# Interpolation hats of the dense path moved from the scalar engine to the vector engine, with the per-engine schedules renumbered

A Trainium2 kernel in raw Bass, reviewed for correctness before it was run.

## The reference

~~~python
import numpy as np
import jax
import jax.numpy as jnp
def _softmax(x, axis=-1):
    return jax.nn.softmax(x, axis=axis)
def _gelu(x):
    return jax.nn.gelu(x, approximate=True)
def _silu(x):
    return jax.nn.silu(x)
def _sigmoid(x):
    return jax.nn.sigmoid(x)
def _layernorm(x, axis=-1, eps=1e-05):
    m = jnp.mean(x, axis=axis, keepdims=True)
    v = jnp.var(x, axis=axis, keepdims=True)
    return (x - m) / jnp.sqrt(v + eps)
def _scatter_add(tgt, idx, src, axis=0):
    return tgt.at[idx].add(src)
def _segment_sum(src, seg, n):
    return jax.ops.segment_sum(src, seg, n)
kernel_name = 'mk_audio_tower_d1_tok_audfeat512_r4_ddf76b'
def setup_inputs(seed: int=0):
    np.random.seed(seed)
    _w = jnp.asarray
    def _rec_inputs():
        import jax
        import jax.numpy as jnp
        _rk = jax.random.key(seed)
        x = -0.00042137 + 0.99996 * jax.random.normal(jax.random.fold_in(_rk, 1), (128, 750, 64), jnp.float32)
        return x
    x = _rec_inputs()
    def _L0_tok_setup():
        import jax, jax.numpy as jnp
        import numpy as np
        import math
        B, L, C_IN = (64, 792, 64)
        D_MODEL, K = (128, 16)
        W = L // K
        def _positional(S, d, dtype):
            pos = jnp.arange(S, dtype=jnp.float32)[:, None]
            div = jnp.exp(jnp.arange(0, d, 2, dtype=jnp.float32) * (-math.log(10000.0) / d))
            pe = jnp.zeros((S, d), jnp.float32)
            pe = pe.at[:, 0::2].set(jnp.sin(pos * div))
            pe = pe.at[:, 1::2].set(jnp.cos(pos * div))
            return pe.astype(dtype)
        def _gather_cols(xt, idx, L_):
            b, c = (xt.shape[0], xt.shape[1])
            valid = (idx >= 0) & (idx < L_)
            idxc = jnp.clip(idx, 0, L_ - 1).reshape(b, 1, -1)
            g = jnp.take_along_axis(xt, jnp.broadcast_to(idxc, (b, c, idxc.shape[-1])), axis=2)
            g = g.reshape(b, c, idx.shape[1], idx.shape[2])
            return jnp.where(valid[:, None], g, 0.0)
        key = jax.random.key(seed)
        ks = jax.random.split(key, 6)
        fan_in = C_IN * K
        std = math.sqrt(2.0 / (1 + 0.01 ** 2) / fan_in)
        return {'x': jax.random.normal(ks[0], (B, L, C_IN), jnp.float32), 'w_off': jax.random.normal(ks[1], (2 * K, C_IN, K), jnp.float32) * std, 'b_off': jax.random.normal(ks[2], (2 * K,), jnp.float32) * 0.02, 'w_def': jax.random.normal(ks[3], (D_MODEL, C_IN, K), jnp.float32) * std, 'b_def': jax.random.normal(ks[4], (D_MODEL,), jnp.float32) * 0.02, 'cls_token': jax.random.normal(ks[5], (1, 1, D_MODEL), jnp.float32)}
    _L0_tok_all = _L0_tok_setup()
    _L0_tok_in = {k: v for k, v in _L0_tok_all.items() if k in ('w_off', 'b_off', 'w_def', 'b_def', 'cls_token')}
    del _L0_tok_all
    def _L0_attn_setup():
        import jax, jax.numpy as jnp
        import numpy as np
        B, S, E, H = (4, 256, 128, 16)
        key = jax.random.key(seed)
        ks = jax.random.split(key, 6)
        return {'x': jax.random.normal(ks[0], (B, S, E), dtype=jnp.float32), 'Wq': jax.random.normal(ks[1], (E, E), dtype=jnp.float32) * E ** (-0.5), 'Wk': jax.random.normal(ks[2], (E, E), dtype=jnp.float32) * E ** (-0.5), 'Wv': jax.random.normal(ks[3], (E, E), dtype=jnp.float32) * E ** (-0.5), 'W1': jax.random.normal(ks[4], (H, 2 * E), dtype=jnp.float32) * (2 * E) ** (-0.5), 'b1': jnp.zeros((H,), dtype=jnp.float32), 'W2': jax.random.normal(ks[5], (1, H), dtype=jnp.float32) * H ** (-0.5), 'b2': jnp.zeros((1,), dtype=jnp.float32)}
    _L0_attn_all = _L0_attn_setup()
    _L0_attn_in = {k: v for k, v in _L0_attn_all.items() if k in ('Wq', 'Wk', 'Wv', 'W1', 'b1', 'W2', 'b2')}
    del _L0_attn_all
    def _L0_ffn_setup():
        import jax, jax.numpy as jnp
        import numpy as np
        B, S, H, E, K, DF, SH = (8, 1024, 128, 8, 2, 128, 128)
        key = jax.random.key(seed)
        ks = jax.random.split(key, 10)
        n = lambda i, shape, sc: jax.random.normal(ks[i], shape, jnp.float32) * sc
        return {'hidden_states': n(0, (B, S, H), 1.0), 'gate_w': n(1, (E, H), 0.05), 'w1': n(2, (E, H, DF), 0.05), 'b1': n(3, (E, DF), 0.01), 'w2': n(4, (E, DF, H), 0.05), 'b2': n(5, (E, H), 0.01), 'sw1': n(6, (H, SH), 0.05), 'sb1': n(7, (SH,), 0.01), 'sw2': n(8, (SH, H), 0.05), 'sb2': n(9, (H,), 0.01)}
    _L0_ffn_all = _L0_ffn_setup()
    _L0_ffn_in = {k: v for k, v in _L0_ffn_all.items() if k in ('gate_w', 'w1', 'b1', 'w2', 'b2', 'sw1', 'sb1', 'sw2', 'sb2')}
    del _L0_ffn_all
    return {'x': x, 'L0_tok_w_off': _L0_tok_in['w_off'], 'L0_tok_b_off': _L0_tok_in['b_off'], 'L0_tok_w_def': _L0_tok_in['w_def'], 'L0_tok_b_def': _L0_tok_in['b_def'], 'L0_tok_cls_token': _L0_tok_in['cls_token'], 'L0_attn_Wq': _L0_attn_in['Wq'], 'L0_attn_Wk': _L0_attn_in['Wk'], 'L0_attn_Wv': _L0_attn_in['Wv'], 'L0_attn_W1': _L0_attn_in['W1'], 'L0_attn_b1': _L0_attn_in['b1'], 'L0_attn_W2': _L0_attn_in['W2'], 'L0_attn_b2': _L0_attn_in['b2'], 'L0_ffn_gate_w': _L0_ffn_in['gate_w'], 'L0_ffn_w1': _L0_ffn_in['w1'], 'L0_ffn_b1': _L0_ffn_in['b1'], 'L0_ffn_w2': _L0_ffn_in['w2'], 'L0_ffn_b2': _L0_ffn_in['b2'], 'L0_ffn_sw1': _L0_ffn_in['sw1'], 'L0_ffn_sb1': _L0_ffn_in['sb1'], 'L0_ffn_sw2': _L0_ffn_in['sw2'], 'L0_ffn_sb2': _L0_ffn_in['sb2']}
def reference(x, L0_tok_w_off, L0_tok_b_off, L0_tok_w_def, L0_tok_b_def, L0_tok_cls_token, L0_attn_Wq, L0_attn_Wk, L0_attn_Wv, L0_attn_W1, L0_attn_b1, L0_attn_W2, L0_attn_b2, L0_ffn_gate_w, L0_ffn_w1, L0_ffn_b1, L0_ffn_w2, L0_ffn_b2, L0_ffn_sw1, L0_ffn_sb1, L0_ffn_sw2, L0_ffn_sb2):
    import jax
    import jax.numpy as jnp
    def _L0_tok_ref(x, w_off, b_off, w_def, b_def, cls_token):
        import jax, jax.numpy as jnp
        import numpy as np
        import math
        B, L, C_IN = (64, 792, 64)
        D_MODEL, K = (128, 16)
        W = L // K
        def _positional(S, d, dtype):
            pos = jnp.arange(S, dtype=jnp.float32)[:, None]
            div = jnp.exp(jnp.arange(0, d, 2, dtype=jnp.float32) * (-math.log(10000.0) / d))
            pe = jnp.zeros((S, d), jnp.float32)
            pe = pe.at[:, 0::2].set(jnp.sin(pos * div))
            pe = pe.at[:, 1::2].set(jnp.cos(pos * div))
            return pe.astype(dtype)
        def _gather_cols(xt, idx, L_):
            b, c = (xt.shape[0], xt.shape[1])
            valid = (idx >= 0) & (idx < L_)
            idxc = jnp.clip(idx, 0, L_ - 1).reshape(b, 1, -1)
            g = jnp.take_along_axis(xt, jnp.broadcast_to(idxc, (b, c, idxc.shape[-1])), axis=2)
            g = g.reshape(b, c, idx.shape[1], idx.shape[2])
            return jnp.where(valid[:, None], g, 0.0)
        b, l, c = x.shape
        w = l // K
        xr = x[:, :w * K, :].reshape(b, w, K, c)
        off = jnp.einsum('bwkc,ock->bow', xr, w_off) + b_off[None, :, None]
        dy = off[:, 0::2]
        dx = off[:, 1::2]
        base = (jnp.arange(w)[None, :] * K + jnp.arange(K)[:, None]).astype(x.dtype)
        px = base[None] + dx
        x0 = jnp.floor(px)
        frac = px - x0
        x0i = x0.astype(jnp.int32)
        xt = x.transpose(0, 2, 1)
        v0 = _gather_cols(xt, x0i, l)
        v1 = _gather_cols(xt, x0i + 1, l)
        wy = jnp.maximum(0.0, 1.0 - jnp.abs(dy))
        val = wy[:, None] * ((1.0 - frac)[:, None] * v0 + frac[:, None] * v1)
        out = jnp.einsum('bckw,dck->bwd', val, w_def) + b_def
        tok = jnp.concatenate([jnp.broadcast_to(cls_token, (b, 1, D_MODEL)), out], axis=1)
        pe = _positional(w + 1, D_MODEL, tok.dtype)
        return tok + pe[None]
    def _L0_attn_ref(x, Wq, Wk, Wv, W1, b1, W2, b2):
        import jax, jax.numpy as jnp
        import numpy as np
        B, S, E, H = (4, 256, 128, 16)
        embed_dim = x.shape[-1]
        Q = jnp.einsum('bse,oe->bso', x, Wq)
        K = jnp.einsum('bse,oe->bso', x, Wk)
        V = jnp.einsum('bse,oe->bso', x, Wv)
        scores = jnp.einsum('bqe,bke->bqk', Q, K) / jnp.sqrt(jnp.float32(embed_dim))
        W1q, W1k = (W1[:, :embed_dim], W1[:, embed_dim:])
        hq = jnp.einsum('bqe,he->bqh', Q, W1q)
        hk = jnp.einsum('bke,he->bkh', K, W1k)
        hid = jnp.tanh(hq[:, :, None, :] + hk[:, None, :, :] + b1)
        est = jnp.einsum('bqkh,h->bqk', hid, W2[0]) + b2[0]
        attn = jax.nn.softmax(scores + est, axis=-1)
        return jnp.einsum('bqk,bke->bqe', attn, V)
    def _L0_ffn_ref(hidden_states, gate_w, w1, b1, w2, b2, sw1, sb1, sw2, sb2):
        import jax, jax.numpy as jnp
        import numpy as np
        B, S, H, E, K, DF, SH = (8, 1024, 128, 8, 2, 128, 128)
        x = hidden_states
        xf = x.reshape(-1, x.shape[-1])
        T = xf.shape[0]
        scores = jax.nn.softmax(xf @ gate_w.T, axis=-1)
        topk_w, topk_i = jax.lax.top_k(scores, K)
        topk_w = topk_w / (topk_w.sum(-1, keepdims=True) + 1e-20)
        combine = jnp.zeros((T, E), xf.dtype).at[jnp.arange(T)[:, None], topk_i].add(topk_w)
        h1 = jax.nn.relu(jnp.einsum('th,ehf->tef', xf, w1) + b1)
        eo = jnp.einsum('tef,efh->teh', h1, w2) + b2
        y = jnp.einsum('te,teh->th', combine, eo)
        shared = jax.nn.relu(xf @ sw1 + sb1) @ sw2 + sb2
        return (y + shared).reshape(x.shape)
    h = _L0_tok_ref(x, L0_tok_w_off, L0_tok_b_off, L0_tok_w_def, L0_tok_b_def, L0_tok_cls_token)
    h = h + _L0_attn_ref(_layernorm(h, axis=-1), L0_attn_Wq, L0_attn_Wk, L0_attn_Wv, L0_attn_W1, L0_attn_b1, L0_attn_W2, L0_attn_b2)
    h = h + _L0_ffn_ref(_layernorm(h, axis=-1), L0_ffn_gate_w, L0_ffn_w1, L0_ffn_b1, L0_ffn_w2, L0_ffn_b2, L0_ffn_sw1, L0_ffn_sb1, L0_ffn_sw2, L0_ffn_sb2)
    return h
_drawn_inputs = setup_inputs
def setup_inputs(seed=0):
    import zlib
    import numpy as np
    out = dict(_drawn_inputs(seed))
    spreads = {'L0_attn_b1': (0.0, 0.8)}
    factors = {'L0_ffn_b1': 21.913, 'L0_ffn_b2': 8.0, 'L0_ffn_sb1': 8.0, 'L0_ffn_sb2': 5.523}
    for name, (base, spread) in spreads.items():
        noise = np.random.default_rng([zlib.crc32(name.encode()), seed]).standard_normal(out[name].shape)
        drawn = base * np.exp(spread * noise) if base else spread * noise
        out[name] = jnp.asarray(drawn.astype(out[name].dtype))
    for name, factor in factors.items():
        out[name] = (out[name] * factor).astype(out[name].dtype)
    return out
~~~

## The kernel before

This version passed the check below.

Parts that the change does not touch are left out, as marked.

~~~python
import concourse.bass as bass
from concourse import mybir
from contextlib import ExitStack
B, L, C = 128, 750, 64
K = 16
W = L // K
D = 128
S = W + 1
NB = 8
GB = 6
UNITS = B // NB
FULLER = (0, 2, 4, 6, 8, 10, 12)
LP = 768
WP = LP // K
NG = 4
BP = NB // 2
GP = GB // 2
WG = WP // 16
NBLK = BP * WG
GBLK = GP * WG
XCOLS = 32 * NBLK
GCOLS = 32 * GBLK
TOK = GCOLS + 2 * W
COLS = NB * S
KP = K // 2
CH = LP // 128
HW = W * NG
RCOLS = 32 * WG
H = 16
E = 8
RT = 94
RN = COLS // RT
TB = -(-RT // 32)
OBLK = -(-COLS // 32)
OLAST = COLS - 32 * (OBLK - 1)
QG = 6
QH = 4 * QG
EPS = 1e-5
ROUND = 8388608.0
TINY = 2.0 ** -126
PACKS = {
# ... lines 42 to 48 left out
FIRST = ("near", "place")
AHEAD = {"m": 0, "e": 0, "r": -1, "f": -2, "g": -2, "d": -2, "c": 1, "b": 1, "n": 1, "h": 2, "k": 1, "j": 2, "a": 3, "p": 3,
         "q": 3, "y": 3, "z": 2, "x": 4, "w": -1}
SHIFTED = {
    "tensor": {"n0": 2, "m0": 1},
    "vector": {"n0": 2, "g0": -1, "n1": 2, "m1": 1, "r7": 0, "g1": -1, "r8": 0, "m2": 1, "g2": -1, "m3": 1, "g3": -1, "m4": 1, "r10": 0, "g4": -1, "r11": 0, "n2": 2, "r12": 0, "r6": 0, "c0": 2, "c1": 2, "c2": 2, "r13": 0},
    "scalar": {"m0": 1, "r6": 0},
    "sync": {"e0": 1, "e1": 1, "e2": 1},
}
ORDER = {
    "tensor": ("fs m1 r7 n1 f0 r8 ds d8 m2 r9 f1 m3 n2 r10 m4 f2 n3 d0 m5 m51 f3 n4 m52 d1 r11 n5 f4 "
               "d2 f5 r12 d3 n6 n7 f6 b3 d4 f7 a3 d5 a4 d6 d7 m0 n0").split(),
    "scalar": ("k0 fs r7 k1 f0 k2 r9 f1 m3 k3 k4 m41 m4 f2 k6 m5 m51 k8 f3 m52 f4 k10 f5 h0 r12 "
               "h1 h2 f6 h3 f7 a3 r6 a4 m0").split(),
    "vector": ("n3 g5 r14 b3 g6 r6 g7 a4 d8 r7 c0 m1 r8 n0 m2 g0 c1 m3 g1 m4 j0 r10 g2 n1 j1 c2 g3 j2 n2 r11 j3 g4 r12 r13").split(),
    "sync": ("y0 w0 p0 q0 x0 z0 e0 e1 e2 d9").split(),
}
ORDERS = {
    -3: {**ORDER, "sync": ("y0 x0 p0 q0").split()},
    -2: {**ORDER, "scalar": ("a3 a4 h0 h1 h2 h3").split(), "sync": ("z0 x0 y0 p0 q0").split()},
}
def wait(eng, sem, n):
    if isinstance(n, int) and n <= 0:
        return
    eng.wait_ge(sem, n)
class Chain:
    def __init__(self, eng, sem):
        self.eng, self.sem, self.n = eng, sem, 0
    def __call__(self, ins):
        ins.then_inc(self.sem, 1)
        self.n += 1
        self.eng.wait_ge(self.sem, self.n)
def audio_tower(nc, x, turned, consts, pw, est, shares, out):
    fp32, bf16, i32 = mybir.dt.float32, mybir.dt.bfloat16, mybir.dt.int32
    ALU, ACT, AX = mybir.AluOpType, mybir.ActivationFunctionType, mybir.AxisListType
    ctx = ExitStack()
    with ctx:
        def sb(name, shape, dt=fp32):
            return ctx.enter_context(nc.sbuf_tensor(name, shape, dt))
        def sem(name):
            return ctx.enter_context(nc.semaphore(name))
        TH = sb("TH", [128, S, S])
# ... lines 91 to 113 left out
        XT = sb("XT", [128, KP, XCOLS])
# ... lines 115 to 124 left out
        G = [sb(f"G{p}", [128, GBLK * 4, 2 * C]) for p in range(2)]
        VAL = sb("VAL", [128, WG * 4, C])
        VT = sb("VT", [128, KP, GCOLS + 2 * W])
        PXB = [sb(f"PXB{p}", [128, NG * WP * 8]) for p in range(2)]
        WYB = [sb(f"WYB{p}", [128, WP * 8]) for p in range(2)]
        XN = [sb(f"XN{p}", [128, 2, CH * C]) for p in range(2)]
        HT = [sb(f"HT{p}", [128, CH // 2, NG, HW]) for p in range(2)]
        h0 = [sb(f"h0{p}", [128, NB, S]) for p in range(2)]
        SQHC = sb("SQHC", [128, 2 * COLS])
        SQ = [SQHC[:, 0:COLS], sb("SQ1", [128, COLS])[:, :]]
        HC = [SQHC[:, COLS:2 * COLS], sb("HC1", [128, COLS])[:, :]]
        EST = SQHC[:, 0:2 * QG * S].rearrange("p (a n) -> p a n", a=2)
        Z = sb("Z", [128, NB, 64])
        XNE = sb("XNE", [128, 2, CH * C])
        PXE = sb("PXE", [128, NG * WP * 8])
        WYE = sb("WYE", [128, WP * 8])
# ... lines 141 to 146 left out
        Y = sb("Y", [128, NB, S])
        V = sb("V", [128, NB // 2, 128])
        hq = sb("hq", [128, S])
        SC = sb("SC", [S, NB, 64])
# ... lines 151 to 153 left out
        PT = sb("PT", [128, NB // 2, 2 * S])
# ... lines 155 to 168 left out
        CB = sb("CB", [128, E, COLS])
        HS = sb("HS", [128, COLS])
        HE = [sb(f"HE{i}", [128, COLS]) for i in range(4)]
        GE = [sb(f"GE{i}", [128, COLS]) for i in range(4)]
        OUTS = [sb(f"OUTS{p}", [128, COLS]) for p in range(2)]
        bank = [ctx.enter_context(nc.psum_tensor(f"bank{i}", [128, 512], fp32)) for i in range(8)]
        awp = bank[1][:, 384:384 + GBLK * 8].rearrange("p (k s) -> p k s", s=2)
        HCB, LNB = (6, 5), (7, 5)
        def cols(t):
            return bank[t][:, 0:COLS]
        const_in, zeroed, psum_zeroed, setup_psum, setup_mats, dve_consts = (
            sem(n) for n in ("const_in", "zeroed", "psum_zeroed", "setup_psum", "setup_mats", "dve_consts"))
        xnx_in, pxx_in, wyx_in = (sem(n) for n in ("xnx_in", "pxx_in", "wyx_in"))
        first_in, experts_in = sem("first_in"), sem("experts_in")
        est_full, est_ready, est_out, est_in = sem("est_full"), sem("est_ready"), sem("est_out"), sem("est_in")
        x_first, x_in = sem("x_first"), sem("x_in")
        gathered = [[sem(f"gathered{p}{j}") for j in range(GP)] for p in range(2)]
        xn_in, px_in, wy_in, out_done = ([sem(f"{n}{p}") for p in range(2)] for n in ("xn_in", "px_in", "wy_in", "out_done"))
        pw_out = sem("pw_out")
        off_full, off_ready, ot_full, ot_read, idx_ready, pw_ready, rest_ready, e_ready = (
            sem(n) for n in ("off_full", "off_ready", "ot_full", "ot_read", "idx_ready", "pw_ready", "rest_ready", "e_ready"))
        nw_abs, e_abs = sem("nw_abs"), sem("e_abs")
        rowx_ready, roww_abs = sem("rowx_ready"), sem("roww_abs")
        off_first, off_first_ready, ot_first, ot_first_read, idx_first = (
            sem(n) for n in ("off_first", "off_first_ready", "ot_first", "ot_first_read", "idx_first"))
        g_free, vt_ready, tok_full, h0_ready = (sem(n) for n in ("g_free", "vt_ready", "tok_full", "h0_ready"))
        abs_ready, hat_ready, ramp_ready, dense_full, dense_read = (
            sem(n) for n in ("abs_ready", "hat_ready", "ramp_ready", "dense_full", "dense_read"))
        hc_full, sq_ready, hc_ready, var_full, diag_ready, rstd_full, z_ready = (
            [sem(f"{n}{i}") for i in range(2)] for n in ("hc_full", "sq_ready", "hc_ready", "var_full", "diag_ready", "rstd_full", "z_ready"))
        hqk_full, y_full, y_ready, v_full, v_ready, add_ready, th_ready = (
            sem(n) for n in ("hqk_full", "y_full", "y_ready", "v_full", "v_ready", "add_ready", "th_ready"))
        s_full, sc_ready, exp_ready, p_ready, pt_full, pt_ready, av_full, h1_ready = (
            sem(n) for n in ("s_full", "sc_ready", "exp_ready", "p_ready", "pt_full",
                             "pt_ready", "av_full", "h1_ready"))
        gl_full, lg_ready, gexp_ready, c_ready, share_out = (
            sem(n) for n in ("gl_full", "lg_ready", "gexp_ready", "c_ready", "share_out"))
        share_in = [sem(f"share_in{i}") for i in range(2)]
        up_full, he_ready, ge_ready, down_done, bias_done, h2_ready = (
            sem(n) for n in ("up_full", "he_ready", "ge_ready", "down_done", "bias_done", "h2_ready"))
        passed = sem("passed")
        dve_chain, act_chain = sem("dve_chain"), sem("act_chain")
        def fuller_before(u):
            return sum(f < u for f in FULLER)
        def dense_before(u):
            return 2 * u + 2 * fuller_before(u)
        def later(u):
            return WG if u == 0 else 0
        def up_bank(u, k):
            return 2 + (9 * u + k) % 2
        def steps(engine, pieces, first, last):
            for s in range(first, last):
                for name in ORDERS.get(s, ORDER)[engine]:
                    u = s + SHIFTED[engine].get(name, AHEAD[name[0]])
                    if name in pieces and 0 <= u < UNITS:
# ... lines 224 to 226 left out
        def _(sp):
# ... lines 228 to 233 left out
            def write_positions(m, h):
                u = 2 * m + h
                sp.wait_ge(pw_ready, u + 1)
                for r, t in ((1, rowx), (0, roww)):
                    q = 32 * (1 - r) + 8
                    first = 0 if u in FULLER else 1
                    dst = pw[u, r].rearrange("e (t c) -> t e c", t=K)
                    sp.dma_start(dst[:, first:2, :], t[q:q + K, first:2, :]).then_inc(pw_out, 16)
            def spread_positions(m, h):
                u = 2 * m + h
# ... lines 244 to 246 left out
                for g in range(NG):
                    sp.dma_start(WYB[h][32 * g:32 * g + 32, :], wy[g].broadcast_to([32, WP * 8])).then_inc(wy_in[h], 16)
            def load_rows(m, h):
                u = 2 * m + h
                if not (isinstance(m, int) and m == 0):
                    sp.wait_ge(dense_read, dense_before(u - 1))
                sp.dma_start(XN[h][:, :, :], x[bass.ds(NB * u + GB, 2), :].rearrange(
                    "b (p n) -> p b n", p=128)).then_inc(xn_in[h], 16)
            def load_extra(m, h):
# ... lines 256 to 259 left out
                if fuller_before(u):
                    sp.wait_ge(dense_read, dense_before(FULLER[fuller_before(u) - 1] + 1))
                sp.dma_start(XNE[:, :, :], x[NB * u + GB - 2:NB * u + GB, :].rearrange(
                    "b (p n) -> p b n", p=128)).then_inc(xnx_in, 16)
                sp.dma_start(PXE[:, :], pw[bass.ds(u, 1), 1, 0].broadcast_to([128, NG * WP * 8])).then_inc(pxx_in, 16)
                wy = pw[bass.ds(u, 1), 0, 0].rearrange("a (g n) -> g a n", g=NG)
                for g in range(NG):
                    sp.dma_start(WYE[32 * g:32 * g + 32, :], wy[g].broadcast_to([32, WP * 8])).then_inc(wyx_in, 16)
            def spread_shares(m, h):
                u = 2 * m + h
# ... lines 270 to 278 left out
            def write_estimate(a):
                def piece(m, h):
                    u = 2 * m + h
                    sp.wait_ge(est_ready, 2 * u + a + 1)
                    dst = est[bass.ds(u, 1), a].rearrange("u g p k -> p (u g) k")
                    sp.dma_start(dst, EST[0:128:4, a, :].rearrange("p (g k) -> p g k", k=S)).then_inc(est_out, 16)
                return piece
            def read_estimate(m, h):
# ... lines 287 to 334 left out
        def _(act):
# ... lines 336 to 338 left out
            def offsets_out(m, h):
# ... lines 340 to 343 left out
                c = 32 * later(u)
                act.activation(off4[:, c:XCOLS], bank[0][:, c:XCOLS], ACT.Identity, bias=cs["boff"][:, 0:1]).then_inc(off_ready, 1)
            def first_offsets_out():
                act.wait_ge(off_first, 1)
                act.activation(off4[:, 0:32 * WG], bank[5][:, 0:32 * WG], ACT.Identity,
                               bias=cs["boff"][:, 0:1]).then_inc(off_first_ready, 1)
            def row_hats(m, h):
                u = 2 * m + h
# ... lines 352 to 360 left out
                act.wait_ge(roww_abs, u + 1)
                act.activation(roww[:, first:2, :], roww[:, first:2, :], ACT.Relu, bias=1.0, scale=-1.0).then_inc(pw_ready, 1)
                for i in range(2):
                    act.activation(e01[h][:, :, :, i], rest[:, :, :], ACT.Abs, bias=float(i)).then_inc(e_abs, 1)
                act.wait_ge(e_abs, 2 * u + 2)
                e = e01[h][:, :, :, :].rearrange("p t n s -> p (t n s)")
                act.activation(e, e, ACT.Relu, bias=1.0, scale=-1.0).then_inc(e_ready, 1)
            def hats(b, half):
                def distances(m, h):
                    u = 2 * m + h
                    if b >= 2 and u not in FULLER:
                        return
                    n = 2 * (dense_before(u) + b) + half
                    src, bb = (PXB[h][:, :], b) if b < 2 else (PXE[:, :], b - 2)
                    if b == 0 and half == 0:
                        act.wait_ge(px_in[h], 16 * (m + 1))
                    if b == 2 and half == 0:
                        act.wait_ge(pxx_in, 16 * (fuller_before(u) + 1))
                    wait(act, dense_full, n - 1)
                    for c in range(CH // 2):
                        act.activation(HT[half][:, c, :, :].rearrange("p g (n w) -> p g n w", n=4),
                                       src.rearrange("p (g n w i) -> p i g n w", g=NG, n=4, i=2)[:, bb, :, :, 0:W],
                                       ACT.Abs, bias=cs["lneg"][:, 3 * half + c:3 * half + c + 1]).then_inc(abs_ready, 1)
                def values(m, h):
                    u = 2 * m + h
                    act.wait_ge(abs_ready, 3 * (2 * (dense_before(u) + b) + half + 1))
                    rows_ = HT[half][:, :, :, :].rearrange("p c g n -> p (c g n)")
                    act.activation(rows_, rows_, ACT.Relu, bias=1.0, scale=-1.0).then_inc(hat_ready, 1)
                return distances, values
            def squares(ln):
                def piece(m, h):
                    act.wait_ge(hc_full[ln], 2 * m + h + 1)
                    act.activation(SQ[ln], cols(HCB[ln]), ACT.Square).then_inc(sq_ready[ln], 1)
                    act.activation(HC[ln], cols(HCB[ln]), ACT.Copy).then_inc(hc_ready[ln], 1)
                return piece
            def value_rows(m, h):
                u = 2 * m + h
                act.wait_ge(v_full, u + 1)
                wait(act, av_full, u)
                act.activation(V[:, :, :], bank[7][:, :].rearrange("p (b n) -> p b n", n=128), ACT.Copy).then_inc(v_ready, 1)
            def hidden_tanh(u, half):
                act.wait_ge(add_ready, 2 * u + half + 1)
                q0, q1 = (0, QH) if half == 0 else (QH, S)
                act.activation(TH[:, q0:q1, :], TH[:, q0:q1, :], ACT.Tanh).then_inc(th_ready, 1)
            def m3(m, h):
                u = 2 * m + h
                act.wait_ge(y_full, u + 1)
                act.activation(Y[:, :, :].rearrange("p b s -> p (b s)"), cols(7), ACT.Copy).then_inc(y_ready, 1)
            def m4(m, h):
                u = 2 * m + h
                hidden_tanh(u, 0)
            def m5(m, h):
                hidden_tanh(2 * m + h, 1)
            def estimates(a):
# ... lines 415 to 418 left out
            def m6(m, h):
                act.wait_ge(sc_ready, 2 * m + h + 1)
                for b in range(NB):
                    ins = act.activation(SC[:, b, 0:S], SC[:, b, 0:S], ACT.Exp, bias=smx[:, b:b + 1],
                                         accum_out=ssum[:, b:b + 1])
                ins.then_inc(exp_ready, 1)
            def m7(m, h):
                act.wait_ge(pt_full, 2 * m + h + 1)
                for i in range(2):
                    ins = act.activation(PT[64 * i:64 * i + 64, :, S * i:S * i + S],
                                         bank[5][64 * i:64 * i + 64, 0:NB // 2 * S].rearrange("p (b s) -> p b s", s=S), ACT.Copy)
                ins.then_inc(pt_ready, 1)
            def m12(m, h):
                act.wait_ge(lg_ready, 2 * m + h + 1)
                act.activation(eg[:, :, :], lg[:, :, :], ACT.Exp).then_inc(gexp_ready, 1)
            def shared_hidden(m, h):
                u = 2 * m + h
                act.wait_ge(up_full, 9 * u + 1)
                wait(act, down_done, 9 * u - 8)
                act.activation(HS[:, 0:COLS], cols(up_bank(u, 0)), ACT.Relu, bias=cs["fb1"][:, E:E + 1]).then_inc(he_ready, 1)
            def hidden(e):
                def piece(m, h):
                    u = 2 * m + h
                    act.wait_ge(up_full, 9 * u + e + 2)
                    wait(act, ge_ready, 8 * u + e - 3)
                    act.activation(HE[e % 4][:, :], cols(up_bank(u, e + 1)), ACT.Relu, bias=cs["fb1"][:, e:e + 1]).then_inc(he_ready, 1)
                return piece
            act.wait_ge(zeroed, 8)
            act.activation(tables[:, :], mean1[:, :], ACT.Copy)
            act.wait_ge(psum_zeroed, 1)
            act.wait_ge(first_in, 16 * len(FIRST))
            pieces = {"m0": squares(0), "m3": m3, "m41": value_rows, "m4": m4, "m5": m5, "m51": estimates(0), "m52": estimates(1),
                      "r6": m6, "r7": m7, "r9": squares(1), "r12": m12,
                      "fs": shared_hidden, "a3": offsets_out, "a4": row_hats}
            pieces.update({f"{'hkkk'[b]}{4 * max(b - 1, 0) + 2 * half + i}": hats(b, half)[i]
                           for b in range(4) for half in range(2) for i in range(2) if i == 0 or b < 2})
            pieces.update({f"f{e}": hidden(e) for e in range(E)})
            first_offsets_out()
            steps("scalar", pieces, -3, -2)
            steps("scalar", pieces, -2, 0)
            act.wait_ge(psum_zeroed, 8)
            act.wait_ge(setup_psum, 3)
            act.activation(scoreB[:, :], bank[2][:, 0:128], ACT.Copy, scale=float(D) ** -0.5).then_inc(setup_mats, 1)
            act.wait_ge(zeroed, 8)
            for qk in range(2):
                for par in range(2):
                    act.activation(w1pad[:, qk, par, H * par:H * par + H], bank[3 + qk][:, 0:H], ACT.Copy).then_inc(setup_mats, 1)
            steps("scalar", pieces, 0, UNITS + 2)
        @block.vector
        def _(dve):
            chain = Chain(dve, dve_chain)
# ... lines 470 to 490 left out
            def places(u, a, z, placed, rested):
# ... lines 492 to 500 left out
                if rested:
                    ins.then_inc(rested, 1)
                else:
                    chain(ins)
# ... lines 505 to 509 left out
            def rstd(ln):
                def piece(m, h):
# ... lines 512 to 522 left out
                    dve.tensor_tensor(diag[ln][:, :, :], ident[0:RT, 0:RT].unsqueeze(1).broadcast_to([RT, RN, RT]),
                                      ry[:, :].unsqueeze(2).broadcast_to([RT, RN, RT]), ALU.mult).then_inc(diag_ready[ln], 1)
                return piece
            def normalize(ln):
                def piece(m, h):
                    dve.wait_ge(rstd_full[ln], 2 * m + h + 1)
                    dve.wait_ge(hc_ready[ln], 2 * m + h + 1)
                    if ln:
                        dve.tensor_tensor(Z2[h][:, :], HC[1], cols(5), ALU.mult).then_inc(z_ready[1], 1)
                    else:
                        dve.tensor_tensor(Z[:, :, 0:S], HC[0].rearrange("p (b s) -> p b s", b=NB),
                                          cols(7).rearrange("p (b s) -> p b s", b=NB), ALU.mult).then_inc(z_ready[0], 1)
                return piece
            def combine(bp):
                def piece(m, h):
                    u = 2 * m + h
                    if bp == GP - 1 and u in FULLER:
                        return
                    if bp == 0:
                        dve.wait_ge(e_ready, u + 1)
                        chain(dve.tensor_tensor(awp.rearrange("p (t n) s -> p t n s", n=4), e01[h][:, :, :, :],
                                                nw[h][:, :, :].unsqueeze(3).broadcast_to([128, GBLK, 4, 2]), ALU.mult))
                    skipped = sum(f <= u and f % 2 == h for f in FULLER) if bp == GP - 1 else 0
                    dve.wait_ge(gathered[h][bp], 16 * 4 * WG * (m + 1 - skipped))
                    k0 = 4 * WG * bp
                    n = 4 * WG
                    pairs = G[h][:, k0:k0 + n, :].rearrange("p k (s c) -> p k s c", s=2)
                    chain(dve.tensor_tensor(pairs, pairs, awp[:, k0:k0 + n, :].unsqueeze(3).broadcast_to([128, n, 2, C]), ALU.mult))
                    dve.tensor_tensor(VAL[:, :, :], pairs[:, :, 0, :], pairs[:, :, 1, :], ALU.add).then_inc(g_free, 1)
                    dve.wait_ge(g_free, GP * u + bp + 1)
                    if bp == 0:
                        wait(dve, tok_full, u)
                    dve.transpose(VT[:, :, 96 * bp:96 * bp + 96].rearrange("p q (t i) -> p t q i", i=32),
                                  VAL[:, :, :].rearrange("p (t n) (c i) -> p t (n c) i", t=WG, i=32)).then_inc(vt_ready, 1)
                return piece
            def ramps(b, half):
                def piece(m, h):
                    u = 2 * m + h
                    if u not in FULLER:
                        return
                    dve.wait_ge(abs_ready, 3 * (2 * (dense_before(u) + b) + half + 1))
                    rows_ = HT[half][:, :, :, :].rearrange("p c g n -> p (c g n)")
                    dve.tensor_scalar(rows_, rows_, 1.0, 0.0, ALU.subtract, ALU.min).then_inc(ramp_ready, 1)
                return piece
            def dense_out(b):
                def piece(m, h):
                    u = 2 * m + h
                    if b >= 2 and u not in FULLER:
                        return
                    dve.wait_ge(dense_full, 2 * (dense_before(u) + b + 1))
                    got = bank[0][:, 0:2 * HW].rearrange("p (c n w) -> p c n w", c=2, n=4)
                    if b < 2:
                        dve.wait_ge(wy_in[h], 16 * NG * (m + 1))
                        dst = VT[:, :, GCOLS + W * b:GCOLS + W * b + W].rearrange("p (n c) w -> p c n w", c=2)
                        src = WYB[h][:, :]
                    else:
                        dve.wait_ge(wyx_in, 16 * NG * (fuller_before(u) + 1))
                        dst = VT[:, :, GCOLS - 96:GCOLS].rearrange("p (n c) (w i) -> p c n i w", c=2, i=2)[:, :, :, b - 2, 0:W]
                        src = WYE[:, :]
                    wait(dve, tok_full, u)
                    wy = src.rearrange("p (n w i) -> p i n w", n=4, i=2)[:, b % 2, :, 0:W]
                    for c in range(2):
                        if b < 2:
                            ins = dve.tensor_tensor(dst[:, c], got[:, c], wy, ALU.mult)
                        else:
                            ins = dve.scalar_tensor_tensor(dst[:, c], got[:, c], -1.0, wy, ALU.mult, ALU.mult)
                    ins.then_inc(dense_read, 1)
                    if b == 3:
                        dve.wait_ge(dense_read, dense_before(u + 1))
                        dve.sem_inc(g_free, 1)
                        dve.sem_inc(vt_ready, 1)
                return piece
            def b3(m, h):
                dve.wait_ge(tok_full, 2 * m + h + 1)
                got = bank[0][:, 0:GCOLS].rearrange("p (a w i) -> p a i w", a=GP, i=2)
                dst = h0[h][:, 0:GB, 1:S].rearrange("p (a i) w -> p a i w", i=2)
                for a in range(GP):
                    dve.tensor_tensor(dst[:, a], got[:, a, :, 0:W], pe_b[:, 1:S].unsqueeze(1).broadcast_to([128, 2, W]), ALU.add)
                dve.tensor_tensor(h0[h][:, GB:NB, 1:S], bank[0][:, GCOLS:TOK].rearrange("p (b w) -> p b w", b=2),
                                  pe_b[:, 1:S].unsqueeze(1).broadcast_to([128, 2, W]), ALU.add).then_inc(h0_ready, 1)
            def m3(m, h):
                dve.wait_ge(hqk_full, 2 * m + h + 1)
                chain(dve.tensor_scalar(hq[:, :], bank[6][:, 0:S], cs["b1h"][:, 0:1], None, ALU.add))
                pair_sums(0)
            def pair_sums(half):
                q0, q1 = (0, QH) if half == 0 else (QH, S)
                dve.tensor_tensor(TH[:, q0:q1, :], hq[:, q0:q1].unsqueeze(2).broadcast_to([128, q1 - q0, S]),
                                  bank[6][:, S:2 * S].unsqueeze(1).broadcast_to([128, q1 - q0, S]), ALU.add).then_inc(add_ready, 1)
            def m4(m, h):
                pair_sums(1)
            def m6(m, h):
# ... lines 614 to 616 left out
                chain(dve.scalar_tensor_tensor(SC[:, :, 0:S], sc, cs["b2col"][0:S, 0:1], SC[:, :, 0:S], ALU.add, ALU.add))
                dve.tensor_reduce(smx[:, :], SC[:, :, 0:S], AX.X, ALU.max, negate=True).then_inc(sc_ready, 1)
            def m7(m, h):
                dve.wait_ge(exp_ready, 2 * m + h + 1)
                chain(dve.reciprocal(sinv[:, :], ssum[:, :]))
                dve.tensor_tensor(SC[:, :, 0:S], SC[:, :, 0:S], sinv[:, :].unsqueeze(2).broadcast_to([S, NB, S]),
                                  ALU.mult).then_inc(p_ready, 1)
            def m8(m, h):
                dve.wait_ge(av_full, 2 * m + h + 1)
                dve.tensor_tensor(h1[h][:, :], cols(5), h0[h][:, :, :].rearrange("p b s -> p (b s)"), ALU.add).then_inc(h1_ready, 1)
            def m12(m, h):
                u = 2 * m + h
# ... lines 629 to 631 left out
                dve.tensor_tensor(lg[:, :, :], glT[:, :, 0:E], gmx[:, :].unsqueeze(2).broadcast_to([128, TB, E]),
                                  ALU.subtract).then_inc(lg_ready, 1)
            def m13(m, h):
                other = lg[:, :, :].unsqueeze(2).broadcast_to([128, TB, E, E])
# ... lines 636 to 641 left out
            def m14(m, h):
                dve.wait_ge(gexp_ready, 2 * m + h + 1)
                chain(dve.scalar_tensor_tensor(gp[:, :, :], rank[:, :, :], 2.0, eg[:, :, :], ALU.is_lt, ALU.mult))
                chain(dve.reduce_sum(gall[:, :], eg[:, :, :], AX.X))
                chain(dve.reduce_sum(gsum[:, :], gp[:, :, :], AX.X))
                chain(dve.scalar_tensor_tensor(gsum[:, :], gall[:, :], 1e-20, gsum[:, :], ALU.mult, ALU.add))
                chain(dve.reciprocal(ginv[:, :], gsum[:, :]))
                chain(dve.tensor_tensor(cw[:, :, 0:E], gp[:, :, :], ginv[:, :].unsqueeze(2).broadcast_to([128, TB, E]), ALU.mult))
                wait(dve, share_out, 16 * RN * (2 * m + h - 1))
                wait(dve, bias_done, 2 * m + h - 1)
                dve.transpose(cwT[h][:, :], cw[:, :, :].rearrange("p t e -> p (t e)")).then_inc(c_ready, 1)
            def weighted(e):
                def piece(m, h):
                    u = 2 * m + h
                    dve.wait_ge(he_ready, 9 * u + e + 2)
                    dve.wait_ge(share_in[e // 4], 16 * (u + 1))
                    wait(dve, down_done, 9 * u + e - (2 if e >= 4 else 3))
                    dve.tensor_tensor(GE[e % 4][:, :], HE[e % 4][:, :], CB[:, e, :], ALU.mult).then_inc(ge_ready, 1)
                return piece
            def d8(m, h):
                u = 2 * m + h
                dve.wait_ge(down_done, 9 * (u + 1))
                wait(dve, out_done[h], 16 * m)
                dve.scalar_tensor_tensor(OUTS[h][:, :], cols(4), cs["sb2"][:, 0:1], h1[h][:, :], ALU.add, ALU.add).then_inc(h2_ready, 1)
            pieces = {"m1": rstd(0), "m2": normalize(0), "m3": m3, "m4": m4, "r6": m6, "r7": m7, "r8": m8, "r10": rstd(1),
                      "r11": normalize(1), "r12": m12, "r13": m13, "r14": m14, "d8": d8, "b3": b3, "a4": stage_a}
            pieces.update({f"c{j}": combine(j) for j in range(GP)})
            pieces.update({f"n{b}": dense_out(b) for b in range(4)})
            pieces.update({f"j{2 * (b - 2) + half}": ramps(b, half) for b in (2, 3) for half in range(2)})
            pieces.update({f"g{e}": weighted(e) for e in range(E)})
            first_places()
            steps("vector", pieces, -3, -1)
            dve.wait_ge(const_in, 16)
            dve.tensor_scalar(pe_b[:, :], cs["peT"][:, :], cs["bdef"][:, 0:1], None, ALU.add).then_inc(dve_consts, 1)
            dve.tensor_tensor(cls_pe[:, :], cs["cls"][:, :], cs["peT"][:, 0:1], ALU.add).then_inc(dve_consts, 1)
            dve.wait_ge(dve_consts, 2)
            chain(dve.tensor_scalar(least[:, :], cs["tri"][:, :], -TINY, TINY, ALU.mult, ALU.add))
            for p in range(2):
                chain(dve.tensor_copy(h0[p][:, :, 0:1], cls_pe[:, :].unsqueeze(1).broadcast_to([128, NB, 1])))
            dve.wait_ge(zeroed, 8)
            steps("vector", pieces, -1, UNITS + 2)
        @block.tensor
        def _(pe):
            def b3(m, h):
                u = 2 * m + h
                if u == 0:
                    pe.wait_ge(const_in, 16)
                pe.wait_ge(vt_ready, GP * (u + 1))
                pe.wait_ge(dense_read, dense_before(u + 1))
                for q in range(KP):
                    mm = pe.matmul(bank[0][:, 0:TOK], wdef[:, q, :], VT[:, q, :], start=(q == 0), stop=(q == KP - 1))
                mm.then_inc(tok_full, 1)
            def a3(m, h):
                u = 2 * m + h
                if isinstance(m, int) and u < 2:
# ... lines 697 to 701 left out
            def offsets(psum, c, z):
# ... lines 703 to 707 left out
                return mm
            def a4(m, h):
                u = 2 * m + h
                c = 32 * later(u)
# ... lines 712 to 718 left out
            def dense(b, half):
                def piece(m, h):
                    u = 2 * m + h
                    if b >= 2 and u not in FULLER:
                        return
                    rows_, bb = (XN[h], b) if b < 2 else (XNE, b - 2)
                    if half == 0:
                        if b:
                            pe.wait_ge(dense_read, dense_before(u) + b)
                        elif u >= UNITS - 1:
                            pe.wait_ge(h0_ready, u)
                        else:
                            pe.wait_ge(rowx_ready, u + 2)
                        if b < 2:
                            pe.wait_ge(xn_in[h], 16 * (m + 1))
                        else:
                            pe.wait_ge(xnx_in, 16 * (fuller_before(u) + 1))
                    if b < 2:
                        pe.wait_ge(hat_ready, 4 * u + 2 * b + half + 1)
                    else:
                        pe.wait_ge(ramp_ready, 4 * fuller_before(u) + 2 * (b - 2) + half + 1)
                    for c in range(2):
                        for k in range(CH // 2):
                            ch = CH // 2 * half + k
                            for g in range(NG):
                                mm = pe.matmul(bank[0][32 * g:32 * g + 32, HW * c:HW * c + HW],
                                               rows_[:, bb, C * ch + 32 * c:C * ch + 32 * c + 32], HT[half][:, k, g, :],
                                               start=(c == 0 and ch == 0), stop=(ch == CH - 1), skip_group_check=True)
                    mm.then_inc(dense_full, 1)
                return piece
            def centered(ln):
                def piece(m, h):
                    u = 2 * m + h
                    if ln:
                        pe.wait_ge(h1_ready, u + 1)
                        src = h1[h][:, :]
                    else:
                        wait(pe, sc_ready, u)
                        pe.wait_ge(h0_ready, u + 1)
                        src = h0[h][:, :, :].rearrange("p b s -> p (b s)")
                    pe.matmul(cols(HCB[ln]), center[:, :], src, start=True, stop=True).then_inc(hc_full[ln], 1)
                return piece
# ... lines 761 to 773 left out
            def spread_rstd(ln):
# ... lines 775 to 778 left out
                return piece
            def values(m, h):
                pe.wait_ge(y_ready, 2 * m + h + 1)
                for b in range(NB // 2):
                    mm = pe.matmul(bank[7][:, 128 * b:128 * b + 128], Z[:, 2 * b:2 * b + 2, :].rearrange("p b s -> p (b s)"),
                                   cs["wvT"][:, :], start=True, stop=True)
                mm.then_inc(v_full, 1)
            def m3(m, h):
                u = 2 * m + h
                pe.wait_ge(z_ready[0], u + 1)
# ... lines 789 to 794 left out
                pe.matmul(cols(7), scoreB[:, :], Z[:, :, 0:S], start=True, stop=True).then_inc(y_full, 1)
            def m5(m, h):
                u = 2 * m + h
                pe.wait_ge(add_ready, 2 * u + 2)
# ... lines 799 to 845 left out
            def down(e):
# ... lines 847 to 855 left out
                return piece
            def d8(m, h):
                pe.wait_ge(c_ready, 2 * m + h + 1)
                for j in range(RN):
# ... lines 860 to 883 left out
def kernel(**inputs):
# ... lines 885 to 925 left out
    host = {
# ... lines 927 to 931 left out
        "w1qT": W1[:, :D].T, "w1kT": W1[:, D:].T, "b1h": np.tile(a["L0_attn_b1"], NB)[:, None],
# ... lines 933 to 945 left out
    for name, v in tables.items():
        v = np.ascontiguousarray(v)
        arrays[f"in_{name}"] = v
        aps[name] = nc.dram_tensor(f"in_{name}", v.shape, mybir.dt.from_np(v.dtype), kind="ExternalInput").ap()
    out = nc.dram_tensor("out_0", (UNITS, D, COLS), mybir.dt.float32, kind="ExternalOutput").ap()
    pw = nc.dram_tensor("pw", (UNITS, 2, 2, NG * WP * 8), mybir.dt.float32, kind="Internal").ap()
    est = nc.dram_tensor("est", (UNITS, 2, QG, 32, S), mybir.dt.float32, kind="Internal").ap()
    shares = nc.dram_tensor("shares", (UNITS, E, COLS), mybir.dt.float32, kind="Internal").ap()
# ... lines 954 to 957 left out
~~~

## The change

The dense interpolation path needs relu(1 - |d|) for every row. The scalar engine used to finish this for the two regular batches, while the vector engine finished it for the two extra batches of fuller units. This version has the scalar engine compute only the absolute distances, and the vector engine turns all of them into min(|d| - 1, 0) in place. The sign is undone by the -1 factor in `dense_out`, and `ramp_ready` disappears because `hat_ready` now counts every half. The aim is to relieve the scalar engine of two long activations per batch.

~~~diff
--- before.py
+++ after.py
@@ -57,16 +57,16 @@
 }
 ORDER = {
     "tensor": ("fs m1 r7 n1 f0 r8 ds d8 m2 r9 f1 m3 n2 r10 m4 f2 n3 d0 m5 m51 f3 n4 m52 d1 r11 n5 f4 "
                "d2 f5 r12 d3 n6 n7 f6 b3 d4 f7 a3 d5 a4 d6 d7 m0 n0").split(),
-    "scalar": ("k0 fs r7 k1 f0 k2 r9 f1 m3 k3 k4 m41 m4 f2 k6 m5 m51 k8 f3 m52 f4 k10 f5 h0 r12 "
-               "h1 h2 f6 h3 f7 a3 r6 a4 m0").split(),
-    "vector": ("n3 g5 r14 b3 g6 r6 g7 a4 d8 r7 c0 m1 r8 n0 m2 g0 c1 m3 g1 m4 j0 r10 g2 n1 j1 c2 g3 j2 n2 r11 j3 g4 r12 r13").split(),
+    "scalar": ("k2 fs r7 f0 k3 r9 f1 m3 k4 m41 m4 f2 k5 m5 m51 k6 f3 m52 f4 k7 f5 h0 r12 "
+               "h1 f6 f7 a3 r6 a4 m0").split(),
+    "vector": ("n3 g5 r14 b3 g6 j0 r6 g7 j1 a4 d8 r7 c0 m1 r8 j2 n0 m2 g0 j3 c1 m3 g1 m4 j4 r10 g2 n1 j5 c2 g3 j6 n2 r11 j7 g4 r12 r13").split(),
     "sync": ("y0 w0 p0 q0 x0 z0 e0 e1 e2 d9").split(),
 }
 ORDERS = {
     -3: {**ORDER, "sync": ("y0 x0 p0 q0").split()},
-    -2: {**ORDER, "scalar": ("a3 a4 h0 h1 h2 h3").split(), "sync": ("z0 x0 y0 p0 q0").split()},
+    -2: {**ORDER, "scalar": ("a3 a4 h0 h1").split(), "sync": ("z0 x0 y0 p0 q0").split()},
 }
 def wait(eng, sem, n):
     if isinstance(n, int) and n <= 0:
         return
@@ -191,10 +191,10 @@
         rowx_ready, roww_abs = sem("rowx_ready"), sem("roww_abs")
         off_first, off_first_ready, ot_first, ot_first_read, idx_first = (
             sem(n) for n in ("off_first", "off_first_ready", "ot_first", "ot_first_read", "idx_first"))
         g_free, vt_ready, tok_full, h0_ready = (sem(n) for n in ("g_free", "vt_ready", "tok_full", "h0_ready"))
-        abs_ready, hat_ready, ramp_ready, dense_full, dense_read = (
-            sem(n) for n in ("abs_ready", "hat_ready", "ramp_ready", "dense_full", "dense_read"))
+        abs_ready, hat_ready, dense_full, dense_read = (
+            sem(n) for n in ("abs_ready", "hat_ready", "dense_full", "dense_read"))
         hc_full, sq_ready, hc_ready, var_full, diag_ready, rstd_full, z_ready = (
             [sem(f"{n}{i}") for i in range(2)] for n in ("hc_full", "sq_ready", "hc_ready", "var_full", "diag_ready", "rstd_full", "z_ready"))
         hqk_full, y_full, y_ready, v_full, v_ready, add_ready, th_ready = (
             sem(n) for n in ("hqk_full", "y_full", "y_ready", "v_full", "v_ready", "add_ready", "th_ready"))
@@ -380,14 +380,9 @@
                     for c in range(CH // 2):
                         act.activation(HT[half][:, c, :, :].rearrange("p g (n w) -> p g n w", n=4),
                                        src.rearrange("p (g n w i) -> p i g n w", g=NG, n=4, i=2)[:, bb, :, :, 0:W],
                                        ACT.Abs, bias=cs["lneg"][:, 3 * half + c:3 * half + c + 1]).then_inc(abs_ready, 1)
-                def values(m, h):
-                    u = 2 * m + h
-                    act.wait_ge(abs_ready, 3 * (2 * (dense_before(u) + b) + half + 1))
-                    rows_ = HT[half][:, :, :, :].rearrange("p c g n -> p (c g n)")
-                    act.activation(rows_, rows_, ACT.Relu, bias=1.0, scale=-1.0).then_inc(hat_ready, 1)
-                return distances, values
+                return distances
             def squares(ln):
                 def piece(m, h):
                     act.wait_ge(hc_full[ln], 2 * m + h + 1)
                     act.activation(SQ[ln], cols(HCB[ln]), ACT.Square).then_inc(sq_ready[ln], 1)
@@ -449,10 +444,9 @@
             act.wait_ge(first_in, 16 * len(FIRST))
             pieces = {"m0": squares(0), "m3": m3, "m41": value_rows, "m4": m4, "m5": m5, "m51": estimates(0), "m52": estimates(1),
                       "r6": m6, "r7": m7, "r9": squares(1), "r12": m12,
                       "fs": shared_hidden, "a3": offsets_out, "a4": row_hats}
-            pieces.update({f"{'hkkk'[b]}{4 * max(b - 1, 0) + 2 * half + i}": hats(b, half)[i]
-                           for b in range(4) for half in range(2) for i in range(2) if i == 0 or b < 2})
+            pieces.update({f"{'hkkk'[b]}{2 * b + half}": hats(b, half) for b in range(4) for half in range(2)})
             pieces.update({f"f{e}": hidden(e) for e in range(E)})
             first_offsets_out()
             steps("scalar", pieces, -3, -2)
             steps("scalar", pieces, -2, 0)
@@ -557,13 +551,13 @@
                 return piece
             def ramps(b, half):
                 def piece(m, h):
                     u = 2 * m + h
-                    if u not in FULLER:
+                    if b >= 2 and u not in FULLER:
                         return
                     dve.wait_ge(abs_ready, 3 * (2 * (dense_before(u) + b) + half + 1))
                     rows_ = HT[half][:, :, :, :].rearrange("p c g n -> p (c g n)")
-                    dve.tensor_scalar(rows_, rows_, 1.0, 0.0, ALU.subtract, ALU.min).then_inc(ramp_ready, 1)
+                    dve.tensor_scalar(rows_, rows_, 1.0, 0.0, ALU.subtract, ALU.min).then_inc(hat_ready, 1)
                 return piece
             def dense_out(b):
                 def piece(m, h):
                     u = 2 * m + h
@@ -581,12 +575,9 @@
                         src = WYE[:, :]
                     wait(dve, tok_full, u)
                     wy = src.rearrange("p (n w i) -> p i n w", n=4, i=2)[:, b % 2, :, 0:W]
                     for c in range(2):
-                        if b < 2:
-                            ins = dve.tensor_tensor(dst[:, c], got[:, c], wy, ALU.mult)
-                        else:
-                            ins = dve.scalar_tensor_tensor(dst[:, c], got[:, c], -1.0, wy, ALU.mult, ALU.mult)
+                        ins = dve.scalar_tensor_tensor(dst[:, c], got[:, c], -1.0, wy, ALU.mult, ALU.mult)
                     ins.then_inc(dense_read, 1)
                     if b == 3:
                         dve.wait_ge(dense_read, dense_before(u + 1))
                         dve.sem_inc(g_free, 1)
@@ -666,9 +657,9 @@
             pieces = {"m1": rstd(0), "m2": normalize(0), "m3": m3, "m4": m4, "r6": m6, "r7": m7, "r8": m8, "r10": rstd(1),
                       "r11": normalize(1), "r12": m12, "r13": m13, "r14": m14, "d8": d8, "b3": b3, "a4": stage_a}
             pieces.update({f"c{j}": combine(j) for j in range(GP)})
             pieces.update({f"n{b}": dense_out(b) for b in range(4)})
-            pieces.update({f"j{2 * (b - 2) + half}": ramps(b, half) for b in (2, 3) for half in range(2)})
+            pieces.update({f"j{2 * b + half}": ramps(b, half) for b in range(4) for half in range(2)})
             pieces.update({f"g{e}": weighted(e) for e in range(E)})
             first_places()
             steps("vector", pieces, -3, -1)
             dve.wait_ge(const_in, 16)
@@ -732,12 +723,9 @@
                         if b < 2:
                             pe.wait_ge(xn_in[h], 16 * (m + 1))
                         else:
                             pe.wait_ge(xnx_in, 16 * (fuller_before(u) + 1))
-                    if b < 2:
-                        pe.wait_ge(hat_ready, 4 * u + 2 * b + half + 1)
-                    else:
-                        pe.wait_ge(ramp_ready, 4 * fuller_before(u) + 2 * (b - 2) + half + 1)
+                    pe.wait_ge(hat_ready, 2 * (dense_before(u) + b) + half + 1)
                     for c in range(2):
                         for k in range(CH // 2):
                             ch = CH // 2 * half + k
                             for g in range(NG):
~~~

## The check

The check is the build for the chip, then a run in the instruction-level simulator with its race detector on. The run must end, and the outputs must be finite and agree with the reference within bounds. The ways it can end:

A. it passes
B. a data race: two accesses to the same memory (SBUF, PSUM or DRAM) that nothing orders, a PSUM bank conflict among them
C. a semaphore race: a wait that different increments can meet, or an increment or clear that is not ordered with a wait and can change what the wait sees
D. deadlock or hang: instructions wait on each other for ever, whether the build finds the cycle, the simulator stops, or the run times out
E. NaN or inf turns up in an output or on the way
F. wrong values: finite, but they differ from the reference by more than the check allows
G. a read of memory that was never written or still holds another tile's data, or an access out of bounds
H. the build refuses the kernel: no space, an operand or instruction that the hardware rules do not allow, or a check of the builder such as low-precision accumulation
I. the chip stops the program with an error

## The review, before the run

**Numerics.** `tensor_scalar(rows_, rows_, 1.0, 0.0, ALU.subtract, ALU.min)` gives min(|d| - 1, 0) = -relu(1 - |d|). `dense_out` now multiplies by -1.0 and `wy` for every `b`, so the sign cancels. `got` is the only PSUM tensor input. Safe.

**Counts.** Number the halves n = 2*(dense_before(u)+b)+half.
- `distances` adds 3 to `abs_ready` per half, and `ramps` waits for 3*(n+1).
- `ramps` adds 1 to `hat_ready`, and the tensor engine waits for n+1.
- Halves that are not fuller are skipped on all three engines by the same test, so n stays contiguous.

**Reuse of `HT[half]`.** Distance n waits `dense_full` >= n-1, so matmul n-2, the last reader of that half, has finished. The in-place ramp is ordered by `abs_ready` before it and `hat_ready` after it. Safe.

**Names.** The new scalar names are h0, h1 and k2 to k7; the vector names are j0 to j7. Each matches its order string, and none is lost.

**Steady state, vector step s.** j0 and j1 serve unit s+2, which the scalar engine's h0 and h1 serve in its own step s.
- There h0 and h1 stand before the scalar a4, so j0 and j1 may stand before the vector a4.
- j2 and j3 need k2 and k3 of scalar step s+1. Those need only n0 and n1 on the tensor engine, which need j0 and j1.
- j4 to j7 take the places of the old j0 to j3.

No cycle here.

**Start-up, step -2.** This place deserves the least trust, because the scalar engine does not use the normal order: `-2: {**ORDER, "scalar": ("a3 a4 h0 h1").split(), ...}`. The vector engine has no override and runs `ORDER["vector"]`.

Vector engine at s = -2:
- n3 and b3 give u = -1, g5 and g6 give u = -4, r14 gives u = -3; all are skipped.
- j0 has AHEAD 2, so u = 0. It is now `ramps(0, 0)`, and the test `b >= 2 and u not in FULLER` does not return. It waits `abs_ready` >= 3.
- j1 waits `abs_ready` >= 6.
- Only then comes a4, AHEAD 3, which is `stage_a` for unit 1.

Scalar engine at s = -2:
- a3 is `offsets_out` for unit 1.
- a4 is `row_hats` for unit 1. It reads `rest` in `act.activation(e01[h][:, :, :, i], rest[:, :, :], ACT.Abs, ...)`. `rest` is made by the vector engine's `places`, signalled through `ins.then_inc(rested, 1)`.
- Then h0 and h1 for unit 0, the first increments of `abs_ready`.

The head of `row_hats` is not shown, but reading unit 1's `rest` must wait for the vector engine's `stage_a` of unit 1. On the vector engine step -3 covers unit 0 only, and `later(u)` splits only unit 0, so unit 1 is placed nowhere earlier.

The cycle is therefore: vector j0(0) waits for scalar h0(0). Scalar h0(0) stands behind scalar a4(1). Scalar a4(1) waits for vector a4(1), which stands behind vector j0(0). `abs_ready` stays at 0.

The tensor engine cannot break it. Its n0 of unit 0 waits `rowx_ready` >= 2 and `hat_ready` >= 1, and the latter comes from j0.

The old version escaped this. The scalar engine made the unit-0 hats of batch 0 itself as h1 and h3, and the first vector j piece stood after a4, c0 and n0. Nothing in the vector list before a4 then waited on `abs_ready`.

The only escape would be a `row_hats` that does not wait for the vector engine for unit 1. That would itself be an unordered read of `rest`, which the earlier passing version rules out.

**Other failures.** Work before this point is unchanged, so no race or bad read should appear first. No tensor is added and one semaphore is removed, so space is not at risk.

Chances: A 4, B 1, C 1, D 91, E 0.5, F 1, G 0.5, H 0.5, I 0.5.

Forecast: D

## The result

The version deadlocked.

~~~text
DeadlockException: Deadlock detected!
simulate(): machine quiescent with 8 timeline(s) still parked — deadlock:
  core 0 I-2237: parked on SemWait { wait: SyncWait { sync_type: semaphore, id: 135, ant_name: Some("ot_read"), wait_mode: sem_ge_imm, wait_value: Some(2), wait_reg: None }, receive_overhead_ns: 8 }
  core 0 I-2239: parked on DeviceAcquire { device: Engine { engine: Activation, component: WAIT_STAGE }, role: OTHER, parts: DeviceParts { mask: 65535, mode: 0 } }
  core 0 I-3895: parked on SemWait { wait: SyncWait { sync_type: semaphore, id: 153, ant_name: Some("abs_ready"), wait_mode: sem_ge_imm, wait_value: Some(3), wait_reg: None }, receive_overhead_ns: 7 }
  core 0 I-3897: parked on DeviceAcquire { device: Engine { engine: DVE, component: WAIT_STAGE }, role: OTHER, parts: DeviceParts { mask: 65535, mode: 0 } }
  core 0 I-3899: parked on DeviceAcquire { device: Engine { engine: DVE, component: WAIT_STAGE }, role: OTHER, parts: DeviceParts { mask: 65535, mode: 0 } }
  core 0 I-690: parked on SemWait { wait: SyncWait { sync_type: semaphore, id: 136, ant_name: Some("idx_ready"), wait_mode: sem_ge_imm, wait_value: Some(2), wait_reg: None }, receive_overhead_ns: 8 }
  core 0 I-7105: parked on SemWait { wait: SyncWait { sync_type: semaphore, id: 142, ant_name: Some("rowx_ready"), wait_mode: sem_ge_imm, wait_value: Some(2), wait_reg: None }, receive_overhead_ns: 12 }
  core 0 I-78: parked on SemWait { wait: SyncWait { sync_type: semaphore, id: 137, ant_name: Some("pw_ready"), wait_mode: sem_ge_imm, wait_value: Some(2), wait_reg: None }, receive_overhead_ns: 0 }
  Core 0: DVE waits for ACT, ACT waits for DVE.
  Core 0: DVE is stuck at I-3895 (TensorScalarPtr, kernel.py:559): abs_ready (Sem153) is 0 and must be >= 3. ACT I-2251 (Activation, kernel.py:381) would add 1, but comes 9 instructions after I-2237, where ACT is stuck; 275 more instructions would add to it.
  Core 0: ACT is stuck at I-2237 (Activation, kernel.py:353): ot_read (Sem135) is 1 and must be >= 2. DVE I-3900 (StreamTranspose, kernel.py:474) would add 1, but comes 3 instructions after I-3895, where DVE is stuck; 14 more instructions would add to it.
  Core 0: PE is stuck at I-7105 (EventSemaphore, just before kernel.py:732): rowx_ready (Sem142) is 1 and must be >= 2. DVE I-3903 (TensorTensor, kernel.py:478) would add 1, but comes 5 instructions after I-3895, where DVE is stuck; 14 more instructions would add to it.
[cut]
~~~

## The repair

A later version passed the same check. Against the failing version:

~~~diff
--- before.py
+++ after.py
@@ -59,19 +59,19 @@
     "tensor": ("fs m1 r7 n1 f0 r8 ds d8 m2 r9 f1 m3 n2 r10 m4 f2 n3 d0 m5 m51 f3 n4 m52 d1 r11 n5 f4 "
                "d2 f5 r12 d3 n6 n7 f6 b3 d4 f7 a3 d5 a4 d6 d7 m0 n0").split(),
     "scalar": ("k2 fs r7 f0 k3 r9 f1 m3 k4 m41 m4 f2 k5 m5 m51 k6 f3 m52 f4 k7 f5 h0 r12 "
                "h1 f6 f7 a3 r6 a4 m0").split(),
     "vector": ("n3 g5 r14 b3 g6 j0 r6 g7 j1 a4 d8 r7 c0 m1 r8 j2 n0 m2 g0 j3 c1 m3 g1 m4 j4 r10 g2 n1 j5 c2 g3 j6 n2 r11 j7 g4 r12 r13").split(),
     "sync": ("y0 w0 p0 q0 x0 z0 e0 e1 e2 d9").split(),
 }
 ORDERS = {
     -3: {**ORDER, "sync": ("y0 x0 p0 q0").split()},
-    -2: {**ORDER, "scalar": ("a3 a4 h0 h1").split(), "sync": ("z0 x0 y0 p0 q0").split()},
+    -2: {**ORDER, "vector": ("a4 j0 j1 c0 j2 n0 j3 c1 j4 n1 j5 c2 j6 n2 j7").split(), "scalar": ("a3 a4 h0 h1").split(), "sync": ("z0 x0 y0 p0 q0").split()},
 }
 def wait(eng, sem, n):
     if isinstance(n, int) and n <= 0:
         return
     eng.wait_ge(sem, n)
 class Chain:
     def __init__(self, eng, sem):
         self.eng, self.sem, self.n = eng, sem, 0
     def __call__(self, ins):
~~~

## Why

**The lines.** Two schedules are played against each other in step -2.
- The vector engine has no entry of its own there, so it runs `ORDER["vector"]`, where the change put `j0` and `j1` before `a4`.
- The scalar engine has one: `"scalar": ("a3 a4 h0 h1").split()`.

**Code order at s = -2.** `AHEAD` gives `j` and `h` 2, so they serve unit 0. It gives `a` 3, so `a4` serves unit 1.
- Vector engine: names before `j0` give negative units and are skipped. The live order begins j0(0), j1(0), a4(1).
- Scalar engine: a3(1), a4(1), h0(0), h1(0).

On the vector engine the waiter j0 precedes a4. On the scalar engine the waiter a4 precedes h0. Each engine's later piece is what the other's earlier piece needs.

**Who waits for whom.**
- j0(0) is `ramps(0, 0)`. Its new guard `if b >= 2 and u not in FULLER:` does not return for b = 0. Its wait is 3 * (2 * 0 + 0 + 1) = 3. The tool shows DVE stuck at kernel.py:559, the `tensor_scalar` of `ramps`, with `abs_ready` 0.
- The three increments come from `distances` (kernel.py:381), as h0(0). The tool places the first of them 9 instructions behind where ACT is stuck.
- ACT is stuck at kernel.py:353, in the head of `row_hats`: `ot_read` is 1 and must be 2. That is the wait for unit 1; unit 0 was served in step -3.
- The missing increment is a DVE StreamTranspose, 3 instructions after I-3895. The next live names there are j1 and a4, so it belongs to a4 (`stage_a`). That body is left out, so this rests on the schedule.

The tensor engine is a victim: `pe.wait_ge(rowx_ready, u + 2)` for unit 0 needs 2, and the second increment is also behind j0. The parked waits on `pw_ready` and `idx_ready` for 2 fit the same stall of unit 1.

Before the change, the vector `j` pieces covered only batches 2 and 3, and the first stood after `a4`. The scalar engine finished the unit-0 hats of batches 0 and 1 alone, so nothing ahead of the vector a4 in that step waited on h0.

**The repair.** One line changes: step -2 gets `"vector": ("a4 j0 j1 c0 j2 n0 j3 c1 j4 n1 j5 c2 j6 n2 j7").split()`. The names it drops all give negative units there. The names it keeps stand in their old order, except that `a4` moves ahead of `j0` and `j1`.

That move is the whole cure. `stage_a` of unit 1 now runs first, `ot_read` can reach 2, ACT gets through a4 to h0, and `abs_ready` reaches 3. No wait was weakened or removed, so this removes the cycle and does not hide it.

The rest of the change stays as it was and passed with the repair: the sign moved into `dense_out`, the renumbered `hat_ready`, the dropped `ramp_ready`, and `ORDER` itself. From step -1 on, scalar h0 and h1 stand before a4, so j0 and j1 before the vector a4 do no harm.

Moving h0 and h1 ahead of a4 in the scalar entry for step -2 might also break the cycle (not run).

## On a chip

Yes, the kernel would hang on a chip as well: both waits are in the program, and the increments they need stand behind them on in-order engines. This rests on the code and tool message, on the Trainium skill's "PSUM — Partial Sum Buffer", which says the scalar and vector queues are strict FIFO, and on its "Debugging Trainium Hangs", which lists an unsatisfiable set of semaphore waits as a cause of hangs. No chip run is shown.

## The review in hindsight

The forecast was D and the cycle it named is the one the tool reports. The deciding step was to list the live pieces of the start-up step per engine, with units computed from `AHEAD`, and to see that "The vector engine has no override and runs `ORDER["vector"]`" while the scalar engine runs a4 before h0.

One detail was inferred, and the stop came at another semaphore. The review tied the scalar wait to `rest`, through `places`. The tool shows ACT stopped in the head of the same piece, on `ot_read`, for a vector transpose; whether a wait for `rest` follows is not shown. Those lines are left out above, and the conclusion did not depend on which semaphore it was: scalar a4(1) waits for vector work behind j0(0) in either case.

Its view that the normal order has no cycle and that the counts and sign are right agrees with the repair, which leaves those lines alone and passes. It named the tensor engine's wait on `rowx_ready` >= 2 as unable to help, and the tool shows that engine parked there.

## What to carry to other kernels

When work moves from one engine to another, the new engine can gain a wait at a new place in its program. Check that place against the producer's order in every schedule, start-up and tail steps included, and not only in the steady state. If one engine has a special order for a step and its partner does not, write out the live pieces of both for that step and look for a pair in opposite order. Correct semaphore totals do not rule this out: here the counts stood unchanged and moving one piece cured it.
